# A change to a kernel

A Trainium2 kernel in raw Bass. Each change is traced through the code before it is run; then its result is given, and at the end why.

## The inputs

From the reference program:

~~~python
kernel_name = 'mk_adaln_d1_jaxref_r8_2c10f5'
~~~

The reference program's inputs, by name, type and shape:

~~~text
L0_attn_hidden_states: float32 [16, 256, 128]
L0_attn_Wq: float32 [256, 128]
L0_attn_Wk: float32 [256, 128]
L0_attn_Wv: float32 [128, 128]
L0_attn_Wo: float32 [128, 128]
L0_ffn_Ws: float32 [128, 8]
L0_ffn_bs: float32 [8]
L0_ffn_W1: float32 [8, 128, 512]
L0_ffn_b1: float32 [8, 512]
L0_ffn_W2: float32 [8, 512, 128]
L0_ffn_b2: float32 [8, 128]
L0_c: float32 [16, 128]
L0_wmod: float32 [128, 768]
~~~

## The kernel

This version passes the check below. Parts that the changes do not touch are left out, as marked.

~~~python
import concourse.bass as bass
from concourse import mybir
from contextlib import ExitStack
def adaln_block_kernel(
    nc: bass.Bass,
    x: bass.AP,
    wqk: bass.AP,
    wv: bass.AP,
    wo: bass.AP,
    ws: bass.AP,
    bs: bass.AP,
    w1: bass.AP,
# ... lines 13 to 18 left out
):
# ... lines 20 to 27 left out
    P = 128
    NTOK, D = x.shape
    NB = c.shape[0]
    SEQ = NTOK // NB
    NT = NTOK // P
# ... lines 33 to 36 left out
    UTOK = UT * P
    UNITS = NT // UT
    BK = 64
    NE = ws.shape[1]
    F = w1.shape[2]
    FC = F // P
    CAP = NTOK // NE
    CT = CAP // P
    EPS_LN = 1e-5
    EPS_DEN = 2e-12
    CORE = 2 * D + NE
    ROW = CORE + D
# ... lines 49 to 54 stand in the diff
    NA = NT - 2 * UT
    NODD = NACT // 64
    SHIFTS = [27, 24, 21, 18, 15, 12, 9, 6, 3, 0]
    COL0, COL3, COL1 = 0, 256, 320
    WH = 260
    W2 = 132
    rows = nc.dram_tensor("token_rows", (NTOK, ROW), fp32).ap()
    modrow = nc.dram_tensor("mod_rows", (4, NB * D), fp32).ap()
    ctx = ExitStack()
    with ctx:
        def sb(name, shape, dt):
            return ctx.enter_context(nc.sbuf_tensor(name, shape, dt))
        def sem(name):
            return ctx.enter_context(nc.semaphore(name))
        xall = sb("xall", [P, NT, D], fp32)
# ... lines 70 to 76 left out
        ident = sb("ident", [P, P], fp32)
# ... lines 78 to 91 left out
        area = sb("area", [P, 4, 16, UTOK], bf16)
        area_f = area[:, :, :, :].rearrange("p a h t -> p (a h t)").bitcast(fp32)
        HALF = 2 * 16 * UTOK // 2
        q_sb = [[area_f[:, (2 * p + g) * UTOK:(2 * p + g + 1) * UTOK] for g in range(2)] for p in range(2)]
        k_bd = [[area_f[:, 4 * UTOK + (2 * p + g) * 2 * UTOK:4 * UTOK + (2 * p + g + 1) * 2 * UTOK]
                 .rearrange("p (b a k) -> p b a k", b=UTOK // BK, a=2) for g in range(2)] for p in range(2)]
        wmod_sb = area_f[:, HALF:HALF + 6 * D]
        taken = [HALF + 6 * D]
        def small(n):
            at = taken[0]
            taken[0] += n * D
            v = area_f[0:NB, at:at + n * D]
# ... lines 104 to 106 left out
        iota_i = area_f[:, taken[0]:taken[0] + CT + CAP].bitcast(i32)
        own2 = area_f[:, taken[0] + CT + CAP:taken[0] + CT + CAP + P].rearrange("p (h e c) -> p h e c", h=2, e=NE)
        area_b = area[:, :, :, :].rearrange("p a h t -> p (a h t)")
        p_all = area_f[:, 0:NTOK // 2]
        p_odd = area_f[:, NTOK // 2:NTOK // 2 + NACT]
        pr_rep = area_f[:, NTOK:NTOK + NTOK // 2].rearrange("p (t e c) -> p t e c", t=NT, e=NE)
        hits0 = area_b[:, 4 * NTOK - NTOK // 2:4 * NTOK - NTOK // 2 + (NT - NA) * NE * NC]\
            .rearrange("p (t c) -> p t c", c=NC)
        hits = area_b[:, 4 * NTOK - NTOK // 2:4 * NTOK]
        signs = area_b[:, 3 * NTOK:3 * NTOK + NACT]
        xg = [area_f[:, HALF + n * CT * ROW:HALF + (n + 1) * CT * ROW].rearrange("p (j r) -> p j r", j=CT)
              for n in range(NXG - 1)]
        xg.append(area_f[:, 0:CT * ROW].rearrange("p (j r) -> p j r", j=CT))
        at = NTOK // 2
        g_sb = area_f[:, at:at + FC * CAP].rearrange("p (k s) -> p k s", k=FC)
        at += FC * CAP
        x_t = [area_f[:, at + n * CAP:at + (n + 1) * CAP] for n in range(2)]
        at += 2 * CAP
        o_b = area_f[:, at:at + CT * D].rearrange("p (j d) -> p j d", j=CT)
        w1_sb = xall[:, :, :].rearrange("p t d -> p (t d)").rearrange("p (e f) -> p e f", e=NE)
        w2_sb = modb[:, 0:2, :, :].rearrange("p a b d -> p (a b d)").rearrange("p (e k d) -> p e k d", e=NE, k=FC)
# ... lines 128 to 135 stand in the diff
        csum = sb("csum", [P, 4], fp32)
        xc1 = sb("xc1", [P, UT, D], fp32)
        row_i = sb("row_i", [P, 1], i32)
        eps_at = sb("eps_at", [P, 2], fp32)
        y_t = [sb(f"y_t{b}", [P, SEQ // 32, 2, 32], fp32) for b in range(2)]
        y_s = sb("y_s", [P, 2 * SEQ // 32, 32], fp32)
        rec = sb("rec", [P, 2 * SEQ // 32, 2], fp32)
        y_n = sb("y_n", [P, 2 * SEQ // 32, 2, HD], fp32)
        y_d = [sb(f"y_d{b}", [P, SEQ], fp32) for b in range(2)]
        gated = sb("gated", [P, 2, D], fp32)
        x1 = [sb(f"x1_{b}", [P, 2, D], fp32) for b in range(2)]
        stats2 = sb("stats2", [P, 2, 6], fp32)
# ... lines 148 to 161 left out
        lg = sb("lg", [P, NE, NT], fp32)
# ... lines 163 to 165 left out
        mx = sb("mx", [P, NT], fp32)
        sh = sb("sh", [P, NE, NT], fp32)
        ex = sb("ex", [P, NE, NT], fp32)
        sm = sb("sm", [P, NT], fp32)
        rsm = sb("rsm", [P, NT], fp32)
        pr = sb("pr", [P, NE, NT], fp32)
        pr_te = sb("pr_te", [P, NT, NE], fp32)
        cand0 = sb("cand0", [P, NC], i32)
        cnt = sb("cnt", [P, 1], fp16)
        cnt_s = sb("cnt_s", [P, 1], fp16)
        reached = sb("reached", [P, NE * NC], fp32)
# ... lines 177 to 180 left out
        digits = sb("digits", [P, len(SHIFTS)], i32)
        part_i = sb("part_i", [P, 1], i32)
        fold = sb("fold", [P, NE * NC], fp16)
        fold_s = sb("fold_s", [P, NE * NC], fp16)
        own = sb("own", [P, NE * NC], fp32)
# ... lines 186 to 190 left out
        after = sb("after", [P, P], bf16)
        slot = sb("slot", [P, CT], fp32)
        slot_i = sb("slot_i", [P, CAP], mybir.dt.int16)
        pick = sb("pick", [P, 2, 4, 2 * NT + 1], bf16)
        pick_t = sb("pick_t", [P, 4, P], bf16)
        at_block = sb("at_block", [P, 1], i32)
        block_first = sb("block_first", [P, 1], fp32)
        n_tile = sb("n_tile", [P, 2, 2], bf16)
        first = sb("first", [P, 2, 2], fp32)
        begun = sb("begun", [P, 4, CAP], bf16)
        low = sb("low", [P, 2, CT, P], bf16)
        inside = sb("inside", [P, NE, CT], fp32)
        idx = sb("idx", [P, NE, CT], i32)
        o_sb = [sb(f"o_sb{n}", [P, CT, D], fp32) for n in range(NOB)]
        ps = ctx.enter_context(nc.psum_tensor("ps", [P, 8, 512], fp32))
# ... lines 206 to 208 left out
        PRE_BANK, NUM_BANK, FIRST_BANK = [2, 5], [0, 7], [1, 4]
# ... lines 210 to 227 left out
        s_of = sem("first_expert_weighted")
# ... lines 229 to 302 left out
        s_ex = sem("exp_ready")
        s_pr = sem("probs_ready")
        s_pte = sem("probs_by_token")
        s_pro = sem("probs_stored")
        s_podd = sem("probs_odd_ready")
        s_pall = sem("probs_second_half_ready")
        s_pex = sem("probs_first_half_ready")
        s_cnt = sem("counted")
        s_h0 = sem("late_tokens_compared")
        s_cns = sem("signs_summed")
        s_tot = sem("totals_psum")
        s_rch = sem("reached_counted")
# ... lines 315 to 320 stand in the diff
        s_bf = sem("block_first_step")
        s_ntp = sem("tile_counts_psum")
        s_ptk = sem("pick_t_psum")
        s_nt = sem("tile_counts_ready")
        s_pkt = sem("pick_t_ready")
        s_fp = sem("first_psum")
        s_first = sem("first_ready")
        s_beg = sem("begun_ready")
        s_sl = sem("slots_psum")
        s_in = sem("inside_ready")
        s_idx = sem("index_ready")
        s_sl0 = sem("first_column_psum")
        s_in0 = sem("first_column_inside")
# ... lines 334 to 344 stand in the diff
        s_g = sem("gelu_ready")
        s_op = sem("expert_psum")
        s_ob = sem("expert_biased")
        s_o = sem("expert_ready")
        s_sc = sem("scattered")
        NX = 3
        def wait(eng, s, v):
            if isinstance(v, int) and v <= 0:
                return
            eng.wait_ge(s, v)
        def units(eng, unit):
            unit(0, 0, True, False)
# ... lines 357 to 367 left out
        def _(eng):
# ... lines 369 to 379 left out
            eng.dma_start(bs_sb[:, :], bs.unsqueeze(0).broadcast_to([P, NE])).then_inc(s_wb, 16)
            eng.wait_ge(s_x, 16)
            for n in range(NX - 1):
                t0, t1 = (2 * UT + k * (NT - 2 * UT) // (NX - 1) for k in (n, n + 1))
# ... lines 384 to 389 left out
            for n, t in enumerate((ga_sb, cb_sb, sb_sb)):
                eng.dma_start(t[:, :, :].rearrange("p b d -> p (b d)"),
                              modrow[n, :].unsqueeze(0).broadcast_to([P, NB * D])).then_inc(s_bc, 16)
# ... lines 393 to 406 left out
            def store_gate(v, bb):
                b = v * 2 + bb
                eng.dma_start(rows[bass.ds(b * SEQ, SEQ), D:2 * D],
                              modrow[3, bass.ds(b * D, D)].unsqueeze(0).broadcast_to([SEQ, D])).then_inc(s_gbrow, 16)
            def copy_x1(v, bb):
                b = v * 2 + bb
                eng.wait_ge(s_x1o[bb], 16 * v + 32)
                eng.dma_start(rows[bass.ds(b * SEQ, SEQ), CORE:ROW], out[bass.ds(b * SEQ, SEQ), :]).then_inc(s_x1r, 16)
# ... lines 415 to 438 left out
        def _(eng):
# ... lines 440 to 442 left out
            nc.gpsimd.memset(ident[:, :], 0.0).then_inc(s_k0, 1)
# ... lines 444 to 452 left out
            nc.gpsimd.affine_select(out=ident[:, :], in_=ident[:, :], compare_op=ALU.not_equal, fill=1.0,
# ... lines 454 to 458 left out
            eng.dma_start(b2_sb[:, :, :].rearrange("p e d -> p (e d)"),
                          b2.rearrange("e d -> (e d)").unsqueeze(0).broadcast_to([P, NE * D])).then_inc(s_bias, 16)
            def routing_constants():
# ... lines 462 to 467 left out
                nc.gpsimd.memset(pick_t[:, :, P - 1:P], 1.0).then_inc(s_cb, 1)
                eng.wait_ge(s_cb, 1)
                nc.gpsimd.affine_select(out=own2[:, :, :, :], in_=own2[:, :, :, :], compare_op=ALU.is_ge, fill=0.0,
                                        base=0, pattern=[[-NE * NC, 2], [-NC, NE], [0, NC]], channel_multiplier=1)
# ... lines 472 to 477 left out
                nc.gpsimd.affine_select(out=sel[:, :], in_=sel[:, :], compare_op=ALU.not_equal, fill=1.0, base=0,
                                        pattern=[[-NC, NE]], channel_multiplier=1)
                nc.gpsimd.iota(part_i[:, :], pattern=[[0, 1]], base=0, channel_multiplier=1)
                nc.gpsimd.iota(iota_i[:, 0:CT], pattern=[[P, CT]], base=0, channel_multiplier=1)
                nc.gpsimd.iota(iota_i[:, CT:CT + CAP], pattern=[[1, CAP]], base=0, channel_multiplier=0).then_inc(s_ci, 1)
                eng.wait_ge(s_ci, 1)
                nc.gpsimd.affine_select(out=own2[:, :, :, :], in_=own2[:, :, :, :], compare_op=ALU.is_ge, fill=0.0,
                                        base=NC - 1, pattern=[[NE * NC, 2], [NC, NE], [0, NC]], channel_multiplier=-1)
# ... lines 486 to 488 left out
                nc.gpsimd.tensor_copy(slot_i[:, :], iota_i[:, CT:CT + CAP]).then_inc(s_ci, 1)
                eng.wait_ge(s_ci, 2)
                nc.gpsimd.tensor_tensor(own[:, :].rearrange("p (e c) -> p e c", e=NE), own2[:, 0, :, :], own2[:, 1, :, :],
                                        ALU.add)
                nc.gpsimd.tensor_tensor(fold[:, :], ident[:, 0:P // 2], ident[:, P // 2:P], ALU.add).then_inc(s_ci, 1)
                eng.wait_ge(s_ci, 3)
                nc.gpsimd.tensor_scalar(fold_s[:, :], fold[:, :], -0.5, None, ALU.mult)
                nc.gpsimd.affine_select(out=before32[:, :], in_=blk32[:, :], compare_op=ALU.is_gt, fill=0.0, base=0,
                                        pattern=[[1, P]], channel_multiplier=-1).then_inc(s_cb, 1)
            def rstd(n, s_mo, s_ve, s_rs, mom, vare, rs):
# ... lines 499 to 501 left out
                nc.gpsimd.tensor_scalar(vare, mom[:, :, 1], EPS_LN, None, ALU.add).then_inc(s_ve, 1)
# ... lines 503 to 508 left out
            def residual_add(v, bb):
# ... lines 510 to 512 left out
                nc.gpsimd.tensor_tensor(x1[bb][:, :, :], gated[:, :, :], xall[:, bass.ds(t0, 2), :], ALU.add)\
                    .then_inc(s_x1, 1)
            def modulate2(v, bb):
# ... lines 516 to 519 left out
                nc.gpsimd.tensor_tensor(h2c[:, :, :], xn2[:, :, :],
                                        cb_sb[:, bass.ds(b, 1), :].broadcast_to([P, 2, D]), ALU.mult).then_inc(s_h2c, 1)
                eng.wait_ge(s_h2c, n + 2)
                nc.gpsimd.tensor_tensor(h2[bb][:, :, :], h2c[:, :, :],
                                        sb_sb[:, bass.ds(b, 1), :].broadcast_to([P, 2, D]), ALU.add).then_inc(s_h2, 1)
            def normalise1(u, par):
                eng.wait_ge(s_rs1, u + 1)
                wait(eng, s_htp, u)
                per_token = lambda t: t.unsqueeze(2).broadcast_to([P, UT, D])
# ... lines 529 to 531 left out
                k = nc.gpsimd.tensor_tensor(xn1[:, :, :], xc1[:, :, :], per_token(rstd1[par][:, :]), ALU.mult)
# ... lines 533 to 555 left out
            nc.gpsimd.tensor_tensor(sh[:, :, 0:NA], lg[:, :, 0:NA], mx[:, 0:NA].unsqueeze(1).broadcast_to([P, NE, NA]),
                                    ALU.subtract).then_inc(s_sha, 1)
            eng.wait_ge(s_exa, 1)
            nc.gpsimd.tensor_tensor(pair4[:, :, :], ex[:, 0:4, 0:NA], ex[:, 4:8, 0:NA], ALU.add).then_inc(s_sma, 1)
            eng.wait_ge(s_sma, 1)
            nc.gpsimd.tensor_tensor(pair2[:, :, :], pair4[:, 0:2, :], pair4[:, 2:4, :], ALU.add).then_inc(s_sma, 1)
            eng.wait_ge(s_sma, 2)
            nc.gpsimd.tensor_tensor(sm[:, 0:NA], pair2[:, 0, :], pair2[:, 1, :], ALU.add).then_inc(s_sma, 1)
            residual_add(v, 0)
            eng.wait_ge(s_rsa, 1)
            nc.gpsimd.tensor_tensor(pr[:, :, 0:NA], ex[:, :, 0:NA], rsm[:, 0:NA].unsqueeze(1).broadcast_to([P, NE, NA]),
                                    ALU.mult).then_inc(s_pra, 1)
            rstd2_of(v, 0)
            eng.wait_ge(s_mol, 1)
            nc.gpsimd.tensor_scalar(last_vare[:, :], last_mom[:, :, 1], EPS_LN, None, ALU.add).then_inc(s_vel, 1)
            eng.wait_ge(s_vel, 1)
            nc.gpsimd.tensor_tensor(last_rstd[:, :], last_vare[:, :], half_neg[:, 0:2], ALU.pow).then_inc(s_rsl, 1)
            def gather(e, j0=0, j1=CT):
                if j0 == 0 and e >= NXG:
                    eng.wait_ge(s_o, CT * (e - NXG + 1))
                for j in range(j0, j1):
                    if j == j0 and (e or j):
                        eng.wait_ge(s_idx, e + 1)
                    eng.indirect_dma_start(out=xg[e % NXG][:, j, :], out_offset=None, in_=rows[:, :],
                                           in_offset=bass.IndirectOffsetOnAxis(ap=idx[:, e, j:j + 1].bitcast(u32), axis=0))\
                       .then_inc(s_xh[j // 2] if e == NE - 1 else s_xg[e % NXG], 16)
            def scatter(e):
                if e:
                    eng.wait_ge(s_sc, 16 * CT * e)
                for j in range(CT):
                    eng.wait_ge(s_o, CT * e + j + 1)
# ... lines 587 to 593 stand in the diff
                eng.wait_ge(s_x1o[bb], 16 * UNITS + 16)
                eng.wait_ge(s_h2o[bb], 16 * UNITS + 16)
            eng.wait_ge(s_gbrow, 16 * 2 * UNITS)
            eng.wait_ge(s_x1r, 16 * 2 * UNITS)
            eng.wait_ge(s_pro, 16)
            gather(0, 0, 1)
            gather(0, 1, CT)
            gather(1)
            gather(2)
            gather(3, 0, 2)
            scatter(0)
            gather(3, 2, 4)
# ... lines 606 to 621 left out
        def _(eng):
# ... lines 623 to 626 left out
            for p in range(2):
                k = nc.scalar.activation(v_bd[p][:, :, :, :].rearrange("p j r d -> p (j r d)")
                                         .rearrange("p (a b) -> p a b", b=P),
                                         ones_f[:, :].unsqueeze(1).broadcast_to([P, 16, P]), ACT.Copy, scale=0.0)
# ... lines 631 to 648 left out
            def v_copies(u, par):
                eng.wait_ge(s_vp, u + 1)
                for rows_of, at in ((slice(BK, P), HD + 1), (slice(0, BK), 0)):
                    k = nc.scalar.activation(v_bd[par][rows_of, :, :, at:at + HD].rearrange("p j r d -> p (j r) d"),
# ... lines 653 to 704 left out
            def repeat(t0, t1, of):
                return nc.scalar.activation(pr_rep[:, t0:t1, :, :],
                                            of[:, :, t0:t1].rearrange("p e t -> p t e").unsqueeze(3)
                                            .broadcast_to([P, t1 - t0, NE, NC]), ACT.Copy)
# ... lines 709 to 724 left out
            nc.scalar.activation(ex[:, :, NA:NT], sh[:, :, NA:NT], ACT.Exp).then_inc(s_ex, 1)
            def count_signs(n):
                eng.wait_ge(s_bs, n + 2)
# ... lines 728 to 734 left out
            for n in range(1, len(SHIFTS) - 1):
                count_signs(n)
                if n == 1:
                    eng.wait_ge(s_pr, 1)
                    nc.scalar.activation(pr_te[:, NA:NT, :].rearrange("p t e -> p e t"), pr[:, :, NA:NT], ACT.Copy).then_inc(s_pte, 1)
                    eng.wait_ge(s_pte, 1)
                    with nc.allow_non_contiguous_dma(reason="eight probabilities a token"):
                        eng.dma_start(rows[:, 2 * D:CORE].rearrange("(t p) e -> p t e", p=P), pr_te[:, :, :]).then_inc(s_pro, 16)
# ... lines 743 to 747 left out
            for h in range(2):
# ... lines 749 to 751 left out
                nc.scalar.activation(pick_t[:, h:4:2, 0:P - 1],
# ... lines 753 to 755 left out
            for n, (e, j0, j1) in enumerate(PIECES):
# ... lines 757 to 761 left out
        def _(eng):
# ... lines 763 to 765 left out
            nc.vector.tensor_scalar(c_den[:, :], c_exp[:, :], 1.0, None, ALU.add).then_inc(s_mv, 1)
# ... lines 767 to 769 left out
            nc.vector.tensor_tensor(c_silu[:, :], c_sb[:, :], c_sig[:, :], ALU.mult).then_inc(s_mv, 1)
# ... lines 771 to 782 left out
            def k_copy(u, par):
# ... lines 784 to 786 left out
                for h in range(2):
                    k = nc.vector.tensor_scalar(k_bd[par][1][:, :, h, :], src, head_m[:, h:h + 1], None, ALU.mult)
                k.then_inc(s_k[1], 1)
            def mask_first(u, qd, bb):
                eng.wait_ge(s_sq, 6 * u + 3 * qd + bb + 2)
                w = wgt[bb]
                m2 = mask[:, :, :].rearrange("p a q -> p (a q)").unsqueeze(1).broadcast_to([P, 4, 2 * BK])
                m1 = mask[:, 0:1, :].broadcast_to([P, 4, BK])
                d = w[:, :, 1, 0:2 * BK]
                nc.vector.scalar_tensor_tensor(d, d, 1.0, m2, ALU.add, ALU.mult)
                d = w[:, :, 0, 0:BK]
                nc.vector.scalar_tensor_tensor(d, d, 1.0, m1, ALU.add, ALU.mult).then_inc(s_mk, 1)
            def mask_2(u, qd):
                eng.wait_ge(s_sq, 6 * u + 3 * qd + 1)
                d = wgt2[qd][:, :, :, 0:BK].rearrange("p c b q -> p (c b) q")
                nc.vector.scalar_tensor_tensor(d, d, 1.0, mask[:, 0:1, :].broadcast_to([P, 8, BK]), ALU.add, ALU.mult)\
                    .then_inc(s_mk, 1)
            def y_out(Q, bb, qd):
                eng.wait_ge(s_pv, Q + 1)
                nc.vector.tensor_scalar(csum[:, 1:4], ps[:, B_PV, SEQ:SEQ + 3], csum[:, 0:1], None, ALU.add).then_inc(s_cs, 1)
                eng.wait_ge(s_cs, Q + 1)
                nc.vector.tensor_tensor(y_t[bb][:, :, qd, :].rearrange("p (i s) k -> p i s k", s=2),
                                        ps[:, B_PV, 0:SEQ].rearrange("p (i s k) -> p i s k", s=2, k=32),
                                        csum[:, :].unsqueeze(2).unsqueeze(3).broadcast_to([P, 4, 2, 32]), ALU.add)\
                    .then_inc(s_yt, 1)
            def y_norm(v, bb):
# ... lines 813 to 819 left out
                nc.vector.tensor_tensor(y_n[:, :, :, :],
                                        y_s[:, :, 0:2 * HD + 2].rearrange("p g (a d) -> p g a d", a=2)[:, :, :, 0:HD],
                                        rec[:, :, :].unsqueeze(3).broadcast_to([P, 2 * SEQ // 32, 2, HD]), ALU.mult)\
# ... lines 823 to 826 left out
            def gate(v, bb, bank=B_PO):
                eng.wait_ge(s_at, 2 * v + bb + 1)
                eng.wait_ge(s_x1, 2 * v + bb + 1)
                nc.vector.tensor_tensor(gated[:, :, :], ps[:, bank, SEQ:2 * SEQ].rearrange("p (t d) -> p t d", t=2),
                                        ga_sb[:, bass.ds(v * 2 + bb, 1), :].broadcast_to([P, 2, D]), ALU.mult)\
# ... lines 832 to 846 left out
            def normalise2(v, bb):
# ... lines 848 to 850 left out
                for t in range(2):
                    k = nc.vector.tensor_scalar(xn2[:, t, :], x1[bb][:, t, :], mom2[:, t, 0:1], rstd2[:, t:t + 1],
                                                ALU.subtract, ALU.mult)
                k.then_inc(s_xn2, 1)
            def last_residual(v):
                eng.wait_ge(s_x1o[1], 16 * v + 16)
                eng.wait_ge(s_ga, 2 * v + 2)
                nc.vector.tensor_tensor(x1[1][:, :, :], gated[:, :, :], xall[:, v * UT + 2:v * UT + 4, :], ALU.add)\
                    .then_inc(s_x1l, 1)
            def last_modulate(v):
# ... lines 861 to 863 left out
                nc.vector.tensor_tensor(y_n2, last_xn2[:, :, :], cb_sb[:, b:b + 1, :].broadcast_to([P, 2, D]), ALU.mult)\
                    .then_inc(s_h2cl, 1)
                eng.wait_ge(s_h2cl, 1)
                nc.vector.tensor_tensor(h2[1][:, :, :], y_n2, sb_sb[:, b:b + 1, :].broadcast_to([P, 2, D]), ALU.add)\
                    .then_inc(s_h2l, 1)
            def logits(v, bb, bank=B_PO):
                swapped = isinstance(v, int) and v == UNITS - 1
                eng.wait_ge(s_lgp, 2 * v + (2 - bb if swapped else bb + 1))
                nc.vector.tensor_tensor(lg[:, :, bass.ds(v * UT + 2 * bb, 2)],
                                        ps[:, bank, SEQ:SEQ + 2 * NE].rearrange("p (t e) -> p e t", t=2),
                                        bs_sb[:, :].unsqueeze(2).broadcast_to([P, NE, 2]), ALU.add).then_inc(s_lg, 1)
# ... lines 875 to 879 left out
            nc.vector.tensor_scalar(ca_t[:, :], ps[:, 0, NB:2 * NB], 1.0, None, ALU.add)
            nc.vector.tensor_copy(sa_t[:, :], ps[:, 0, 2 * NB:3 * NB]).then_inc(s_mv, 1)
            eng.wait_ge(s_hi, 1)
            nc.vector.tensor_scalar(head_odd[:, :], head_i[:, :], FD, None, ALU.bitwise_and).then_inc(s_hm, 1)
            eng.wait_ge(s_hm, 1)
            nc.vector.tensor_scalar(head_m[:, 1:2], head_odd[:, :], 1.0 / FD, None, ALU.mult).then_inc(s_hm, 1)
            eng.wait_ge(s_hm, 2)
            nc.vector.tensor_scalar(head_m[:, 0:1], head_m[:, 1:2], -1.0, 1.0, ALU.mult, ALU.add).then_inc(s_hm, 1)
            nc.vector.tensor_scalar(row_i[:, :], head_i[:, :], 31, None, ALU.bitwise_and).then_inc(s_hm, 1)
            eng.wait_ge(s_hm, 4)
            nc.vector.tensor_scalar(eps_at[:, 0:1], row_i[:, :], HD, EPS_DEN, ALU.is_equal, ALU.mult)
            nc.vector.tensor_scalar(eps_at[:, 1:2], row_i[:, :], 2 * HD + 1, EPS_DEN, ALU.is_equal, ALU.mult).then_inc(s_hm, 1)
            eng.wait_ge(s_hm, 5)
            nc.vector.tensor_tensor(csum[:, 0:1], eps_at[:, 0:1], eps_at[:, 1:2], ALU.add).then_inc(s_hm, 1)
            eng.wait_ge(s_rs1, 1)
            for t in range(UT):
                k = nc.vector.tensor_scalar(xn1[:, t, :], xall[:, t, :], mom1[0][:, t, 0:1], rstd1[0][:, t:t + 1],
                                            ALU.subtract, ALU.mult)
# ... lines 898 to 909 left out
            for h in range(2):
                k = nc.vector.tensor_scalar(k_bd[0][0][:, :, h, :], ps[:, B_FR, :].rearrange("p (b k) -> p b k", k=BK),
                                            head_m[:, h:h + 1], None, ALU.mult)
# ... lines 913 to 918 left out
            def gates():
                eng.wait_ge(s_mv, 6)
                g = mod_sb[:, 2:6:3, :]
                nc.vector.tensor_scalar(g_sign[:, :, :], g, 0.0, 2.0, ALU.is_ge, ALU.mult)
                nc.vector.scalar_tensor_tensor(g_mag[:, :, :], g, -1.0, g, ALU.mult, ALU.max).then_inc(s_mv, 1)
# ... lines 924 to 926 left out
                nc.vector.scalar_tensor_tensor(modout[:, 0:4:3, :], g_sign[:, :, :], 1.0, g_mag[:, :, :],
                                               ALU.subtract, ALU.mult)
                nc.vector.tensor_scalar(modout[:, 1, :], mod_sb[:, 4, :], 1.0, None, ALU.add)
# ... lines 930 to 1002 left out
            eng.wait_ge(s_h2o[0], 16 * v + 16)
            eng.wait_ge(s_xn2, 2 * v + 1)
            nc.vector.tensor_tensor(h2c[:, :, :], xn2[:, :, :], cb_sb[:, 2 * v:2 * v + 1, :].broadcast_to([P, 2, D]), ALU.mult)\
                .then_inc(s_h2c, 1)
            eng.wait_ge(s_rsl, 1)
            for t in range(2):
                k = nc.vector.tensor_scalar(last_xn2[:, t, :], x1[1][:, t, :], last_mom[:, t, 0:1], last_rstd[:, t:t + 1],
                                            ALU.subtract, ALU.mult)
            k.then_inc(s_xnl, 1)
            last_modulate(v)
            eng.wait_ge(s_h2c, 2 * v + 2)
# ... lines 1014 to 1032 stand in the diff
            def count_from(c0, c1, n):
                eng.wait_ge(s_bs, n + 2)
                with nc.allow_low_precision(reason="whole numbers up to 2048 are exact in float16"):
                    nc.vector.tensor_scalar(hits[:, c0:c1], p_all[:, c0:c1], base[:, 1:2].bitcast(fp32), 0.0, ALU.is_ge, ALU.add,
                                            accum_out=cnt[:, :]).then_inc(s_cnt, 1)
            eng.wait_ge(s_pall, 1)
            count_from(NACT, NACT + 512, 0)
            logits(v, 1, T_BANK)
            logits(v, 0)
            done = [0]
            def link(ins):
                done[0] += 1
                ins.then_inc(s_r, 1)
                eng.wait_ge(s_r, done[0])
            eng.wait_ge(s_lg, 2 * UNITS + 1)
# ... lines 1048 to 1053 stand in the diff
            nc.vector.tensor_tensor(pr[:, :, NA:NT], ex[:, :, NA:NT], rsm[:, NA:NT].unsqueeze(1).broadcast_to([P, NE, NT - NA]),
                                    ALU.mult).then_inc(s_pr, 1)
            eng.wait_ge(s_pr, 1)
            for n in range(2):
                t0 = NA + n * UT
                nc.vector.tensor_copy(pr_rep[:, t0:t0 + UT, :, :],
                                      pr[:, :, t0:t0 + UT].rearrange("p e t -> p t e").unsqueeze(3)
                                      .broadcast_to([P, UT, NE, NC])).then_inc(s_repl, 1)
            eng.wait_ge(s_repl, 2)
            eng.wait_ge(s_h0, 1)
# ... lines 1064 to 1069 stand in the diff
                    eng.wait_ge(s_pall, 2)
                if last:
                    eng.wait_ge(s_pex, 2)
                if n:
                    count_from(0 if last else NACT, 2 * NACT, n)
                summed = shift >= 9
                if summed:
                    nc.vector.tensor_scalar(next_base[:, 0:1], base[:, 0:1], -2.0 ** shift, None, ALU.add)
                    nc.vector.scalar_tensor_tensor(next_base[:, 1:2], base[:, 0:1], -2.0 ** shift,
                                                   digits[:, n + 1:n + 2], ALU.add, ALU.add).then_inc(s_nb, 1)
# ... lines 1080 to 1085 stand in the diff
                eng.wait_ge(s_rch, n + 1)
                if summed:
                    eng.wait_ge(s_nb, n + 1)
                    nc.vector.scalar_tensor_tensor(base[:, :], steps_up[:, :].broadcast_to([P, 2]), 2.0 ** shift,
                                                   next_base[:, :], ALU.mult, ALU.add).then_inc(s_bs, 1)
                    continue
                nc.vector.tensor_scalar(delta[:, :], steps_up[:, :], -1.0, 2.0 ** shift, ALU.add, ALU.mult)\
                    .then_inc(s_dl, 1)
                eng.wait_ge(s_dl, n - sum(t >= 9 for t in SHIFTS) + 1)
                if last:
                    nc.vector.tensor_tensor(base[:, 0:1], base[:, 0:1], delta[:, :], ALU.bitwise_or).then_inc(s_bs, 1)
                else:
                    nc.vector.tensor_tensor(base[:, :], next_base[:, :], delta[:, :].broadcast_to([P, 2]),
                                            ALU.bitwise_or).then_inc(s_bs, 1)
            eng.wait_ge(s_bs, len(SHIFTS) + 2)
            nc.vector.tensor_scalar(thr_sel[:, :], sel[:, :], base[:, 0:1].bitcast(fp32), None, ALU.mult)\
                .then_inc(s_ts, 1)
            eng.wait_ge(s_thp, 1)
            for h in range(2):
                thr_b = ps[:, 4, 64 + 4 * h:68 + 4 * h].unsqueeze(2).broadcast_to([P, 4, NT])
                nc.vector.tensor_tensor(pick[:, h, :, 1:NT + 1], pr[:, 4 * h:4 * h + 4, :], thr_b, ALU.is_gt)
                nc.vector.tensor_tensor(pick[:, h, :, NT + 1:2 * NT + 1], pr[:, 4 * h:4 * h + 4, :], thr_b, ALU.is_equal)\
# ... lines 1108 to 1115 left out
            def count_inside(e, j0=0, j1=CT):
# ... lines 1117 to 1121 left out
                for j in range(j0, j1):
                    k = nc.vector.tensor_scalar(low[:, e % 2, j, 0:P - 1], ps[:, bank, j * P:(j + 1) * P - 1],
                                                slot[:, j:j + 1], -float(P), ALU.is_le, ALU.add,
# ... lines 1125 to 1129 left out
                nc.vector.tensor_copy(x_t[n % 2][:, j0 * P:j1 * P], ps[:, 6 + n % 2, j0 * P:j1 * P]).then_inc(s_xt, 1)
            count_inside(0, 0, 1)
            eng.wait_ge(s_in0, 1)
            nc.vector.scalar_tensor_tensor(idx[:, 0, 0:1], ps[:, SLOT_BANK[4], P - 1:P], float(P), inside[:, 0, 0:1],
                                           ALU.mult, ALU.add).then_inc(s_idx0, 1)
            count_inside(0, 1, CT)
            for e in range(NE):
                if 0 < e < NE - 1:
                    count_inside(e + 1)
                j0 = 0 if e else 1
                eng.wait_ge(s_in, e + 1)
                nc.vector.scalar_tensor_tensor(idx[:, e, j0:], ps[:, SLOT_BANK[e], (j0 + 1) * P - 1:512:P], float(P),
# ... lines 1142 to 1169 stand in the diff
                    if e:
                        eng.wait_ge(s_o, c - CT + 1)
# ... lines 1172 to 1183 stand in the diff
        @block.tensor
        def _(eng):
            mm = nc.tensor.matmul
            tr = nc.tensor.transpose
            def to_h_t(u):
                eng.wait_ge(s_xn1, u + 1)
                wait(eng, s_q, 2 * u)
                for t in range(UT):
                    k = tr(ps[:, B_FR, t * P:(t + 1) * P], xn1[:, t, :], ident[:, :])
                k.then_inc(s_htp, 1)
            def project_q(u, g):
                eng.wait_ge(s_ht, u + 1)
# ... lines 1196 to 1199 left out
                mm(ps[:, B_FR if g else B_F2, :], wqk_sb[:, 2 * g, :], h_t[:, :], start=True, stop=True)\
                    .then_inc(s_qp, 1)
            def project_k(u, g):
# ... lines 1203 to 1205 left out
                mm(ps[:, B_F2 if g else B_FR, :], wqk_sb[:, 2 * g + 1, :], h_t[:, :], start=True, stop=True)\
                    .then_inc(s_kp, 1)
            def project_v(u):
                eng.wait_ge(s_q, 2 * u + 1)
                for j in range(UTOK // BK):
                    for hh in range(2):
                        k = mm(ps[BK * hh:BK * hh + BK, B_F2, j * BK:(j + 1) * BK], h_t[:, j * BK:(j + 1) * BK],
                               wv_sb[:, hh, :], start=True, stop=True)
                k.then_inc(s_vp, 1)
            def score(par, qd, bb, key, cc, col):
                t0 = bb * SEQ
                r = slice(2 * FD * cc, 2 * FD * cc + 2 * FD)
                return mm(ps[:, cc, col:col + SEQ - key * BK],
# ... lines 1219 to 1234 left out
            def weighted(u, par, qd, bb):
# ... lines 1236 to 1240 left out
                for j in range(4):
                    for cc in range(4):
                        k = mm(ps[32 * cc:32 * cc + 32, B_PV, j * BK:SEQ + (3 if j < 3 else 0)],
# ... lines 1244 to 1246 left out
            def project_out(v, bb, bank=B_PO):
# ... lines 1248 to 1252 left out
                for t in range(2):
                    k = mm(ps[:, bank, SEQ + t * P:SEQ + (t + 1) * P], y_d[bb][:, t * P:(t + 1) * P], wo_sb[:, :],
                           start=True, stop=True)
                k.then_inc(s_at, 1)
            def to_h2_t(v, bb, last=False):
# ... lines 1258 to 1265 left out
                for t in range(2):
                    k = tr(ps[:, bank, t * P:(t + 1) * P], h2[bb][:, t, :], ident[:, :])
                k.then_inc(s_h2pl if last and bb else s_h2p, 1)
            def route(v, bb, bank=B_PO):
# ... lines 1270 to 1274 left out
                for t in range(2):
                    k = mm(ps[:, bank, SEQ + t * NE:SEQ + (t + 1) * NE], h_now[:, t * P:(t + 1) * P], ws_sb[:, :],
                           start=True, stop=True)
                k.then_inc(s_lgp, 1)
            def keep_warm(n):
                for i in range(n):
                    mm(ps[:, B_PV, 0:P], wqk_sb[:, 0, :], wqk_sb[:, 1, :], start=True, stop=True)
            def by_candidate(i):
                return tr(ps[:, i // 4, i % 4 * P:(i % 4 + 1) * P],
                          pr_rep[:, 2 * i:2 * i + 2, :, :].rearrange("p t e c -> p (t e c)"), ident[:, :])
            def keep_busy(n):
                for i in range(n):
                    mm(ps[:, B_PV, :], begun[:, 0, 0:P], begun[:, 0, :], start=True, stop=True)
# ... lines 1288 to 1291 left out
            tr(ps[:, 0, 0:NB], c_silu[:, :], ident[0:NB, 0:NB]).then_inc(s_mt, 1)
            eng.wait_ge(s_mv, 4)
            eng.wait_ge(s_wm, 16)
            mm(ps[:, 0, NB:2 * NB], wmod_sb[:, D:2 * D], c_t[:, :], start=True, stop=True)
            mm(ps[:, 0, 2 * NB:3 * NB], wmod_sb[:, 0:D], c_t[:, :], start=True, stop=True).then_inc(s_mt, 1)
# ... lines 1297 to 1304 left out
            def unit(u, par, first, last):
# ... lines 1306 to 1310 left out
                if first:
                    mm(ps[0:NB, B_PO, :], c_t[:, :], wmod_sb[:, 0:512], start=True, stop=True)
                    mm(ps[0:NB, B_PV, 0:256], c_t[:, :], wmod_sb[:, 512:768], start=True, stop=True).then_inc(s_mt, 1)
# ... lines 1314 to 1320 left out
                if not first:
                    weighted(v, 1 - par, 1, 1)
# ... lines 1323 to 1326 left out
                weighted(u, par, 0, 0)
# ... lines 1328 to 1335 left out
                weighted(u, par, 0, 1)
# ... lines 1337 to 1345 left out
                weighted(u, par, 1, 0)
# ... lines 1347 to 1350 left out
            weighted(v, 1, 1, 1)
# ... lines 1352 to 1402 left out
            for n in range(len(SHIFTS)):
                last = n == len(SHIFTS) - 1
                if not last:
                    eng.wait_ge(s_cns, n + 1)
                    mm(ps[:, 4, 0:NE * NC], cnt_s[:, 0:1].broadcast_to([P, P]), fold_s[:, :], start=True, stop=False)
                eng.wait_ge(s_cnt, n + 1)
                k = mm(ps[:, 4, 0:NE * NC], cnt[:, 0:1].broadcast_to([P, P]), fold[:, :], start=last, stop=(n > 0))
                if n == 0:
                    eng.wait_ge(s_h0, 2)
                    for t in range(NT - NA):
                        k = mm(ps[:, 4, 0:NE * NC], upto[:, P - 1:P].broadcast_to([P, P]),
                               hits0[:, t * NE:(t + 1) * NE, :].rearrange("p e c -> p (e c)"), start=False, stop=(t == NT - NA - 1))
# ... lines 1415 to 1421 left out
            mm(ps[:, 4, 64:64 + NE], ones_f[:, :], thr_sel[:, :], start=True, stop=True).then_inc(s_thp, 1)
            eng.wait_ge(s_bf, 3)
            for h in range(2):
                eng.wait_ge(s_pick, h + 1)
                for a in range(2):
                    for q in range(4):
                        k = mm(ps[32 * q:32 * q + 32, NUM_BANK[h], a:a + 1], pick[:, h, q, 1 + 32 * a:33 + 32 * a],
                               upto[:, P - 1:P], start=True, stop=True)
                k.then_inc(s_ntp, 1)
                for a in range(2):
                    for q in range(4):
                        at = ps[32 * q:32 * q + 32, PRE_BANK[h], a * P:(a + 1) * P]
                        mm(at, pick[:, h, q, 1 + 32 * a:33 + 32 * a], upto[:, :], start=True, stop=False)
                        k = mm(at, pick[:, h, q, 32 * a:32 + 32 * a], after[:, :], start=False, stop=True)
                k.then_inc(s_ptk, 1)
                eng.wait_ge(s_nt, h + 1)
                at = FIRST_BANK[h]
                mm(ps[:, at, 0:2], before32[:, :], n_tile[:, h, :], start=True, stop=False, skip_group_check=True)
                mm(ps[:, at, 1:2], blk32[:, :], n_tile[:, h, 0:1], start=False, stop=True, skip_group_check=True)\
                    .then_inc(s_fp, 1)
            for h in range(2):
# ... lines 1443 to 1446 left out
                for j in range(CT):
                    for a in range(2):
                        for q in range(4):
                            g = 2 * a + h
                            bank = SLOT_BANK[4 if h == j == q == 0 else 4 * h + q]
                            k = mm(ps[:, bank, j * P:(j + 1) * P],
                                   begun[32 * q:32 * q + 32, g, j * P:(j + 1) * P],
                                   pick_t[32 * q:32 * q + 32, g, :], start=(a == 0), stop=(a == 1))
                    if h == 0 and j == 0:
                        k.then_inc(s_sl0, 1)
                k.then_inc(s_sl, 1)
            eng.wait_ge(s_wf, 16 * (1 + NE))
            def to_x_t(n):
                e, j0, j1 = PIECES[n]
                if e == NE - 1:
                    eng.wait_ge(s_xh[j0 // 2], 32)
# ... lines 1463 to 1484 stand in the diff
                    else:
                        eng.wait_ge(s_idx, k + 2)
                    mm(ps[:, k, j0 * P:j1 * P], w1_sb[:, e, k * P:(k + 1) * P], x_t[n % 2][:, j0 * P:j1 * P],
# ... lines 1488 to 1499 stand in the diff
                    eng.wait_ge(s_idx, NE)
                for j in range(j0, j1):
                    if CT * e + j >= 2:
                        eng.wait_ge(s_ob, CT * e + j - 1)
                    for k in range(FC):
                        last = mm(ps[:, 4 + j % 2, j * P:(j + 1) * P], g_sb[:, k, j * P:(j + 1) * P], w2_sb[:, e, k, :],
                                  start=(k == 0), stop=(k == FC - 1))
                    last.then_inc(s_op, 1)
                if LATE <= n + 1 < len(PIECES):
                    to_x_t(n + 1)
def kernel(L0_attn_hidden_states, L0_attn_Wq, L0_attn_Wk, L0_attn_Wv, L0_attn_Wo, L0_ffn_Ws, L0_ffn_bs, L0_ffn_W1,
           L0_ffn_b1, L0_ffn_W2, L0_ffn_b2, L0_c, L0_wmod):
# ... lines 1512 to 1539 left out
~~~

## The check

Each version is built for the chip and then run in the instruction-level simulator with its race detector on. The run must end, and the outputs must be finite and agree with the reference within bounds. A version can fail by a data race, a semaphore race, a deadlock, NaN or inf, wrong values, a read of memory that it has not written, or a refusal by the build. The simulator fills memory that was never written with NaN and refuses most reads of bytes that still belong to an earlier tile.

## Change 1, to the kernel above

~~~diff
--- before.py
+++ after.py
@@ -49,6 +49,7 @@
     NC = 8
     NXG = 5
     NOB = 3
+    NPLAIN = 3
     PIECES = [(e, 0, CT) for e in range(NE - 1)] + [(NE - 1, 0, 2), (NE - 1, 2, CT)]
     LATE = NXG + 1
     NACT = 1024
@@ -128,8 +129,11 @@
         v_bd = [sb(f"v_bd{p}", [P, UTOK // BK, PAIRS, 32], fp32) for p in range(2)]
         wgt = [sb(f"wgt{p}", [P, 4, 2, WH], fp32) for p in range(2)]
         wgt2 = [sb(f"wgt2{p}", [P, 4, 2, W2], fp32) for p in range(2)]
-        same = area_f[:, at + CT * D:at + CT * D + CT * CAP].rearrange("p (j s) -> p j s", j=CT)
-        idx_f = sb("idx_f", [P, 2, CT], fp32)
+        at += CT * D
+        same = area_f[:, at:at + NPLAIN * CT * CAP].rearrange("p (i j s) -> p i j s", i=NPLAIN, j=CT)
+        at += NPLAIN * CT * CAP
+        w_out = area_f[:, at:at + NPLAIN * CT * D].rearrange("p (i j d) -> p i j d", i=NPLAIN, j=CT)
+        idx_f = sb("idx_f", [P, NPLAIN + 1, CT], fp32)
         head_i = sb("head_i", [P, 1], i32)
         head_odd = sb("head_odd", [P, 1], i32)
         head_m = sb("head_m", [P, 2], fp32)
@@ -315,6 +319,7 @@
         s_nb = sem("next_base_ready")
         s_dl = sem("delta_ready")
         s_bs = sem("base_ready")
+        s_dg = sem("digits_ready")
         s_ts = sem("threshold_selected")
         s_thp = sem("threshold_psum")
         s_pick = sem("picked")
@@ -334,11 +339,11 @@
         s_idx0 = sem("first_column_index")
         s_xg = [sem(f"gathered{n}") for n in range(NXG)]
         s_xh = [sem(f"last_rows{n}") for n in range(2)]
-        s_if = sem("first_indices_in_float")
-        s_row = sem("second_indices_in_rows")
+        s_if = sem("indices_in_float")
+        s_row = sem("indices_in_rows")
         s_same = sem("same_tokens_marked")
-        s_mg = sem("first_outputs_by_second_slot")
-        s_xm = sem("second_base_ready")
+        s_mg = sem("former_outputs_by_slot")
+        s_xm = sem("x1_and_former_outputs_ready")
         s_xtp = sem("x_t_psum")
         s_xt = sem("x_t_ready")
         s_h1 = sem("hidden_psum")
@@ -587,7 +592,7 @@
                     eng.indirect_dma_start(out=out[:, :],
                                            out_offset=bass.IndirectOffsetOnAxis(ap=idx[:, e, j:j + 1].bitcast(u32), axis=0),
                                            in_=o_sb[e % NOB][:, j, :], in_offset=None,
-                                           compute_op=ALU.add if e > 1 else ALU.bypass)\
+                                           compute_op=ALU.add if e > NPLAIN else ALU.bypass)\
                        .then_inc(s_sc, 16)
             eng.wait_ge(s_idx0, 1)
             for bb in range(2):
@@ -1014,19 +1019,12 @@
             nc.vector.tensor_tensor(h2[0][:, :, :], h2c[:, :, :], sb_sb[:, 2 * v:2 * v + 1, :].broadcast_to([P, 2, D]), ALU.add)\
                 .then_inc(s_h2, 1)
             eng.wait_ge(s_cb, 2)
-            for n, shift in enumerate(SHIFTS):
-                k = nc.vector.tensor_scalar(digits[:, n:n + 1], part_i[:, :], NC - 1, shift, ALU.bitwise_and,
-                                        ALU.logical_shift_left)
-            k.then_inc(s_bs, 1)
+            def digit(n):
+                return nc.vector.tensor_scalar(digits[:, n:n + 1], part_i[:, :], NC - 1, SHIFTS[n], ALU.bitwise_and,
+                                               ALU.logical_shift_left)
+            digit(0).then_inc(s_bs, 1)
             nc.vector.tensor_scalar(cand0[:, :], iota_i[:, CT:CT + NC], SHIFTS[0], None, ALU.logical_shift_left)\
                 .then_inc(s_h0, 1)
-            nc.vector.tensor_scalar(at_block[:, :], part_i[:, :], 31, None, ALU.bitwise_and).then_inc(s_bf, 1)
-            eng.wait_ge(s_bf, 1)
-            nc.vector.tensor_scalar(block_first[:, :], at_block[:, :], 0.0, -float(NT), ALU.is_equal, ALU.mult)\
-                .then_inc(s_bf, 1)
-            eng.wait_ge(s_bf, 2)
-            nc.vector.tensor_scalar(pick_t[:, 2:4, P - 1:P], block_first[:, :].unsqueeze(1).broadcast_to([P, 2, 1]), 1.0, None,
-                                    ALU.add).then_inc(s_bf, 1)
             eng.wait_ge(s_bs, 1)
             nc.vector.memset(base[:, 0:1], 0)
             nc.vector.tensor_copy(base[:, 1:2], digits[:, 0:1]).then_inc(s_bs, 1)
@@ -1048,6 +1046,9 @@
             link(nc.vector.tensor_reduce(mx[:, NA:NT], lg[:, :, NA:NT].rearrange("p e t -> p t e"), AX.X, ALU.max))
             nc.vector.tensor_tensor(sh[:, :, NA:NT], lg[:, :, NA:NT], mx[:, NA:NT].unsqueeze(1).broadcast_to([P, NE, NT - NA]),
                                     ALU.subtract).then_inc(s_sh, 1)
+            for n in range(1, len(SHIFTS)):
+                k = digit(n)
+            k.then_inc(s_dg, 1)
             eng.wait_ge(s_ex, 1)
             link(nc.vector.tensor_reduce(sm[:, NA:NT], ex[:, :, NA:NT].rearrange("p e t -> p t e"), AX.X, ALU.add))
             link(nc.vector.reciprocal(rsm[:, NA:NT], sm[:, NA:NT]))
@@ -1064,6 +1065,7 @@
             nc.vector.tensor_tensor(hits0, pr_rep[:, NA:NT, :, :].rearrange("p t e c -> p (t e) c"),
                                     cand0[:, :].bitcast(fp32).unsqueeze(1).broadcast_to([P, (NT - NA) * NE, NC]),
                                     ALU.is_ge).then_inc(s_h0, 1)
+            eng.wait_ge(s_dg, 1)
             for n, shift in enumerate(SHIFTS):
                 last = n == len(SHIFTS) - 1
                 if n == 1:
@@ -1080,6 +1082,14 @@
                 elif not last:
                     nc.vector.tensor_copy(next_base[:, 0:1], base[:, 0:1])
                     nc.vector.tensor_tensor(next_base[:, 1:2], base[:, 0:1], digits[:, n + 1:n + 2], ALU.bitwise_or)
+                if n == 0:
+                    nc.vector.tensor_scalar(at_block[:, :], part_i[:, :], 31, None, ALU.bitwise_and).then_inc(s_bf, 1)
+                    eng.wait_ge(s_bf, 1)
+                    nc.vector.tensor_scalar(block_first[:, :], at_block[:, :], 0.0, -float(NT), ALU.is_equal, ALU.mult)\
+                        .then_inc(s_bf, 1)
+                    eng.wait_ge(s_bf, 2)
+                    nc.vector.tensor_scalar(pick_t[:, 2:4, P - 1:P], block_first[:, :].unsqueeze(1).broadcast_to([P, 2, 1]), 1.0, None,
+                                            ALU.add).then_inc(s_bf, 1)
                 eng.wait_ge(s_tot, n + 1)
                 nc.vector.scalar_tensor_tensor(reached[:, :], ps[:, 4, 0:NE * NC], float(CAP if last else CAP - NACT),
                                                own[:, :], ALU.is_ge, ALU.mult, accum_out=steps_up[:, :])                    .then_inc(s_rch, 1)
@@ -1142,28 +1152,29 @@
                                                inside[:, e, j0:], ALU.mult, ALU.add).then_inc(s_idx, 1)
                 if e == 0:
                     count_inside(1)
-                if e == 1:
-                    eng.wait_ge(s_idx, 2)
-                    nc.vector.tensor_copy(idx_f[:, :, :], idx[:, 0:2, :]).then_inc(s_if, 1)
                 if e == 5:
                     x_copy(0)
-            eng.wait_ge(s_row, 1)
-            for j in range(CT):
-                k = nc.vector.tensor_scalar(same[:, j, :], ps[:, 7, :], idx_f[:, 0, j:j + 1], None, ALU.is_equal)
-            k.then_inc(s_same, 1)
+            eng.wait_ge(s_idx, NPLAIN + 1)
+            nc.vector.tensor_copy(idx_f[:, :, :], idx[:, 0:NPLAIN + 1, :]).then_inc(s_if, 1)
             eng.wait_ge(s_bias, 32)
             for n, (e, j0, j1) in enumerate(PIECES):
+                if 1 <= e <= NPLAIN:
+                    eng.wait_ge(s_row, e)
+                    for i in range(e):
+                        for j in range(CT):
+                            k = nc.vector.tensor_scalar(same[:, i, j, :], ps[:, 6 + e % 2, :], idx_f[:, i, j:j + 1], None,
+                                                        ALU.is_equal)
+                    k.then_inc(s_same, 1)
                 if n + 1 < LATE:
                     x_copy(n + 1)
                 if e >= NOB:
                     eng.wait_ge(s_sc, 16 * CT * (e - NOB + 1))
                 g = xg[e % NXG]
-                if e == 1:
-                    eng.wait_ge(s_mg, 1)
+                if 1 <= e <= NPLAIN:
+                    eng.wait_ge(s_mg, e)
                     nc.vector.tensor_tensor(g[:, :, CORE:ROW], g[:, :, CORE:ROW],
-                                            ps[:, 7, :].rearrange("p (j d) -> p j d", j=CT), ALU.add).then_inc(s_xm, 1)
-                    eng.wait_ge(s_xm, 1)
-                weighted_into = o_sb[2] if e == 0 else o_sb[e % NOB]
+                                            ps[:, 6 + e % 2, :].rearrange("p (j d) -> p j d", j=CT), ALU.add).then_inc(s_xm, 1)
+                    eng.wait_ge(s_xm, e)
                 for j in range(j0, j1):
                     c = CT * e + j
                     eng.wait_ge(s_op, c + 1)
@@ -1172,12 +1183,13 @@
                     nc.vector.tensor_tensor(o_b[:, j, :], ps[:, 4 + j % 2, j * P:(j + 1) * P], b2_sb[:, e, :], ALU.add)\
                         .then_inc(s_ob, 1)
                     eng.wait_ge(s_ob, c + 1)
-                    nc.vector.scalar_tensor_tensor(weighted_into[:, j, :], o_b[:, j, :],
+                    weighted = w_out[:, e, j, :] if e < NPLAIN else o_sb[e % NOB][:, j, :]
+                    nc.vector.scalar_tensor_tensor(weighted, o_b[:, j, :],
                                                    g[:, j, 2 * D + e:2 * D + e + 1], g[:, j, D:2 * D],
-                                                   ALU.mult, ALU.mult).then_inc(s_o if e > 1 else s_of, 1)
-                    if e < 2:
+                                                   ALU.mult, ALU.mult).then_inc(s_of if e <= NPLAIN else s_o, 1)
+                    if e <= NPLAIN:
                         eng.wait_ge(s_of, c + 1)
-                        nc.vector.tensor_tensor(o_sb[e][:, j, :], weighted_into[:, j, :], g[:, j, CORE:ROW], ALU.add)\
+                        nc.vector.tensor_tensor(o_sb[e % NOB][:, j, :], weighted, g[:, j, CORE:ROW], ALU.add)\
                             .then_inc(s_o, 1)
                 if LATE <= n + 1 < len(PIECES):
                     x_copy(n + 1)
@@ -1463,22 +1475,24 @@
                 else:
                     eng.wait_ge(s_xg[e % NXG], 16 * CT * (e // NXG + 1))
                 if n == 1:
-                    eng.wait_ge(s_same, 1)
-                if n == 3:
-                    eng.wait_ge(s_xm, 1)
+                    eng.wait_ge(s_idx, 6)
+                if 3 <= n <= NPLAIN + 2:
+                    eng.wait_ge(s_xm, n - 2)
                 if n >= 2:
                     eng.wait_ge(s_xt, n - 1)
                 for j in range(j0, j1):
                     k = tr(ps[:, 6 + n % 2, j * P:(j + 1) * P], xg[e % NXG][:, j, 0:D], ident[:, :])
                 k.then_inc(s_xtp, 1)
             to_x_t(0)
-            eng.wait_ge(s_idx, 6)
-            eng.wait_ge(s_if, 1)
-            for j in range(CT):
-                k = mm(ps[:, 7, j * P:(j + 1) * P], idx_f[:, 1, j:j + 1].broadcast_to([P, P]), ident[:, :], start=True, stop=True)
-            k.then_inc(s_row, 1)
             for n, (e, j0, j1) in enumerate(PIECES):
                 eng.wait_ge(s_xt, n + 1)
+                if 1 <= e <= NPLAIN:
+                    if e == 1:
+                        eng.wait_ge(s_if, 1)
+                    for j in range(CT):
+                        k = mm(ps[:, 6 + e % 2, j * P:(j + 1) * P], idx_f[:, e, j:j + 1].broadcast_to([P, P]), ident[:, :],
+                               start=True, stop=True)
+                    k.then_inc(s_row, 1)
                 for k in range(FC):
                     if n:
                         eng.wait_ge(s_g, FC * (n - 1) + k + 1)
@@ -1488,12 +1502,14 @@
                        start=True, stop=True).then_inc(s_h1, 1)
                 if n + 1 < LATE:
                     to_x_t(n + 1)
-                if n == 1:
-                    eng.wait_ge(s_of, CT)
+                if 1 <= e <= NPLAIN:
+                    eng.wait_ge(s_same, e)
+                    eng.wait_ge(s_of, CT * e)
                     for j in range(CT):
-                        for i in range(CT):
-                            k = mm(ps[:, 7, j * P:(j + 1) * P], same[:, i, j * P:(j + 1) * P], o_sb[2][:, i, :],
-                                   start=(i == 0), stop=(i == CT - 1))
+                        for i in range(e):
+                            for q in range(CT):
+                                k = mm(ps[:, 6 + e % 2, j * P:(j + 1) * P], same[:, i, q, j * P:(j + 1) * P], w_out[:, i, q, :],
+                                       start=(i == q == 0), stop=(i == e - 1 and q == CT - 1))
                     k.then_inc(s_mg, 1)
                 eng.wait_ge(s_g, FC * n + FC)
                 if n == 0:
~~~

### Trace

1. The hunks in order.
   - Constants: NPLAIN = 3.
   - Area views: `same` becomes three planes, `w_out` is new behind it, `idx_f` becomes [P, 4, CT].
   - Semaphores: `s_dg` is added, four are relabelled.
   - Scatter: accumulate only for e > 3.
   - Vector constants: `digits` column 0 stays early; the block_first chain leaves.
   - After `sh`: columns 1 to 9 of `digits`, then `s_dg`; a wait on `s_dg` before the digit loop.
   - Loop n == 0: the block_first chain with `s_bf` re-enters.
   - Vector expert loop: `same` per expert, merge from bank 6 + e%2, `w_out` in place of o_sb[2].
   - PE: waits in `to_x_t`, row matmuls and merge matmuls per expert on banks 6 and 7.

2. Sizes. `mm(..., wqk_sb[:, 2 * g, :], h_t[:, :])` fills a whole 512-column bank, and `UT` transposes of P columns fit one bank, so UT = 4 and UTOK = 512. `wmod_sb[:, 512:768]` ends a 6*D range, so D = 128. The 4 + 4 split of `ex` gives NE = 8. `same` compares a 512-wide bank against CAP columns, so CAP = 512, CT = 4, NTOK = 4096, NT = 32. `w1_sb` lays NT*D = 4096 over 8 experts, so F = 512 and FC = 4. CORE = 264, ROW = 392.

3. Area map, in fp32 elements per partition. `area` is 4*16*512 bf16, which is 16384 fp32, and HALF = 8192.
   - xg[0] 8192–9760, xg[1] 9760–11328, xg[2] 11328–12896, xg[3] 12896–14464, xg[4] 0–1568 (CT*ROW = 1568).
   - `at` starts at 2048: g_sb 2048–4096, x_t 4096–5120, o_b 5120–5632.
   - Old `same`: 5632–7680, below HALF.
   - New `same`: 3*4*512 = 6144 elements, 5632–11776. Planes: [0] 5632–7680, [1] 7680–9728, [2] 9728–11776.
   - `w_out`: w_out[0] 11776–12288, w_out[1] 12288–12800, w_out[2] 12800–13312.
   The slice stays inside 16384, so nothing is out of bounds, but planes 1 and 2 and all of `w_out` lie in the gathered rows. Question: does anything keep the lifetimes apart?

4. w_out[0] against xg[2]. xg[2][:, 1, :] is 11720–12112 and xg[2][:, 2, :] is 12112–12504. `w_out[:, 0, 0, :]` is 11776–11904, inside row tile j = 1. The writer at e = 0 is Vector: `weighted = w_out[:, e, j, :] if e < NPLAIN`. The other writer is the DMA of `gather(2)`, issued by GpSimd after `eng.wait_ge(s_idx, e + 1)`, that is 3, and finishing into `s_xg[2]`.

5. Edges into Vector's e = 0 write. It follows `x_copy(0)`, `x_copy(1)`, `s_op` at 1 and `s_ob` at 1. On PE, the expert matmuls at n = 0 follow `to_x_t(1)`, whose gather wait is `s_xg[1]`, 64. The first wait on `s_xg[2]` is in `to_x_t(2)`, called at n = 1. That call comes after the e = 0 second-layer matmuls in PE program order. GpSimd's completion of gather(1) says nothing of gather(2): the Trainium skill, in DMA: Bandwidth & Descriptors, states that only the full completion semaphore shows that data has landed and that DMAs on one queue are not ordered. So two writes to 11776–11904 have no order between them.

6. The left-out lines could add a wait inside `x_copy` (1125–1129). Those lines belong to code that both versions share, and the printed Vector lines of e = 0 need no xg[2]. The PE hunk prints the general gather wait as `16 * CT * (e // NXG + 1)` on the piece's own buffer. No printed line supplies the edge.

7. Even with the order gather, then Vector, the value fails. `to_x_t(2)` transposes `xg[e % NXG][:, j, 0:D]`; for j = 1 that is 11720–11848, partly replaced by weighted outputs. In the other order w_out[0] is replaced by rows before the merge matmul reads it. Also, at e = 2 `same` plane 1 covers xg[0] while gather(5) refills xg[0] after `s_o` at 4, with no edge. Plane 2 at e = 3 covers xg[1]; w_out[2] straddles xg[2] and xg[3].

8. Digit move. `digits` reads only `part_i`, which GpSimd wrote before `s_cb` 2, and Vector waited for that. Column 0 is followed by `s_bs` 1, then the base copy gives `s_bs` 2, as the `n + 2` counts need. Columns 1 to 9 are first read at n = 0 in `next_base`, after `eng.wait_ge(s_dg, 1)`. Closed.

9. block_first chain. Its three increments are still made once each, with waits at 1 and 2. PE first uses the values behind `eng.wait_ge(s_bf, 3)`, after the digit loop. `pick_t[:, 2:4, P - 1:P]` follows the memset before `s_cb` 1; ScalarE writes 0:P − 1 only. Closed.

10. Banks 6 and 7. At e = 1 the row matmul writes bank 7 after `s_xt` 2, so x_t(1) has been copied out. `to_x_t(2)` uses bank 6; `to_x_t(3)` on bank 7 waits `s_xm` 1. At e = 2 bank 6 is taken after `s_xt` 3 and `to_x_t(4)` waits `s_xm` 2; at e = 3, bank 7 after `s_xt` 4 and `to_x_t(5)` waits `s_xm` 3. PE's overwrite of the row matmul by the merge waits `s_same` e. Each merge group runs start to stop column block by column block, so no open group is cleared.

11. Deadlock question. Vector at e = 1 waits `s_row` 1 (PE at n = 1 after `s_xt` 2), marks `same`, then `x_copy(2)` needs `to_x_t(2)`, which PE issues before it waits `s_same`. `s_of` at 4*e is complete after expert e − 1. `s_xm` 1 precedes what PE needs at n = 2. The same pattern holds for e = 2 and 3. No cycle.

12. `idx_f` copies rows 0 to 3 after `s_idx` 4; PE reads rows 1 to 3 after `s_if` 1. `s_o` still counts one per column: e ≤ 3 through the second add, later through the product. o_sb[0] is reused at e = 3 after `s_sc` 64. `idx_f` grows 32 bytes. Nothing fails here.

13. Weighing. The unordered overlap of w_out[0] with gather(2) into xg[2] comes first, at expert 0, and is independent of schedule as a missing order. Wrong values would follow if the detector did not stop the run. The forecast is a data race in SBUF.

Verdict before the run: it fails with a data race (chance of passing: 3 in 100).

### Result

The version failed with a data race.

~~~text
RaceCondition: Single-core race (core 0)
WRITE(area) without proper synchronization with prior op WRITE(area) that updates gathered2 to 32, but this WRITE only waited on gathered2 >= 0. The prior op is SDMA packets on SWDGE queue 0 (qPoolDynamic) engines 0,1,2,3,4,5,6,7,8,9,10,11,12,13,14,15 (#11 on engine 0).
Prior Instruction I-775 :  PL DMACopy out=[dt.float32@area_set+11720:[[16384, 128], [1, 392]]] in=[dt.float32@token_rows_set:[[392, 4096], [1, 392]], dt.uint32@idx_set+9:[[32, 128], [1, 1]], R[Pool_last_index_773]] queue=qPoolDynamic mode=Copy oob_is_err=True cce_op=AluOpType.bypass single_packet=False ant_dge_precooked=False  update:S[gathered2]+=16
Current Instruction I-2611 : DVE TensorScalarPtr wait:S[expert_biased]>=1 out=[dt.float32@area_set+11776:[[16384, 128], [1, 128]]] in=[dt.float32@area_set+5120:[[16384, 128], [1, 128]], dt.float32@area_set+8448:[[16384, 128], [1, 1]], dt.float32@area_set+8320:[[16384, 128], [1, 128]]] op0=AluOpType.mult reverse0=False op1=AluOpType.mult reverse1=False apply_transpose=False is_tensor_scalar_addr=False is_scalar_tensor_tensor=True is_tensor_tensor_scan=False negate_second_output=False  update:S[first_expert_weighted]++1
~~~

## Trying a fix

Steps 4 and 5 of the trace found this fault. The prior write at 11720, updating gathered2, is row tile 1 of xg[2]; the current write at 11776 is `w_out[:, 0, 0, :]`. Step 7's overlaps of `same` planes 1 and 2 need the same separation from gathered rows.

~~~diff
--- before.py
+++ after.py
@@ -131,6 +131,8 @@
         wgt2 = [sb(f"wgt2{p}", [P, 4, 2, W2], fp32) for p in range(2)]
         at += CT * D
-        same = area_f[:, at:at + NPLAIN * CT * CAP].rearrange("p (i j s) -> p i j s", i=NPLAIN, j=CT)
-        at += NPLAIN * CT * CAP
+        same = [area_f[:, at:at + CT * CAP].rearrange("p (j s) -> p j s", j=CT)]
+        for plane in v_bd:
+            same.append(plane[:, :, :, :].rearrange("p j r d -> p (j r d)").rearrange("p (j s) -> p j s", j=CT))
+        at = HALF + (NXG - 1) * CT * ROW
         w_out = area_f[:, at:at + NPLAIN * CT * D].rearrange("p (i j d) -> p i j d", i=NPLAIN, j=CT)
         idx_f = sb("idx_f", [P, NPLAIN + 1, CT], fp32)
@@ -1163,5 +1165,5 @@
                     for i in range(e):
                         for j in range(CT):
-                            k = nc.vector.tensor_scalar(same[:, i, j, :], ps[:, 6 + e % 2, :], idx_f[:, i, j:j + 1], None,
+                            k = nc.vector.tensor_scalar(same[i][:, j, :], ps[:, 6 + e % 2, :], idx_f[:, i, j:j + 1], None,
                                                         ALU.is_equal)
                     k.then_inc(s_same, 1)
@@ -1509,5 +1511,5 @@
                         for i in range(e):
                             for q in range(CT):
-                                k = mm(ps[:, 6 + e % 2, j * P:(j + 1) * P], same[:, i, q, j * P:(j + 1) * P], w_out[:, i, q, :],
+                                k = mm(ps[:, 6 + e % 2, j * P:(j + 1) * P], same[i][:, q, j * P:(j + 1) * P], w_out[:, i, q, :],
                                        start=(i == q == 0), stop=(i == e - 1 and q == CT - 1))
                     k.then_inc(s_mg, 1)
~~~

Plane 0 keeps 5632–7680; planes 1 and 2 take the two 2048-element `v_bd` buffers, whose attention reads precede PE's `s_row` increments. `w_out` takes 14464–16000, behind xg[3] and inside 16384. No allocation grows. The bank and semaphore orders of steps 10 and 11 stand. The remaining risk is a left-out line that aliases `v_bd` or the area's tail with data still live in the expert loop, or a second fault hidden by the race. Chance of passing: 85 in 100.

The patched version passed the check.

The run confirms that the printed moves clear the race and that values agree; the patched version was not run on a chip. It cures the fault: no wait is added, and `NPLAIN = 3` and all three merges stay. Moving `same` planes 1 and 2 was not tested apart from moving `w_out`. That nothing live aliases `v_bd` or the area's tail was a guess at left-out lines, named as a risk; the pass supports it. No further place needs mending.

## Why change 1 failed

Two writers of the same bytes need an order between them. Where a gather writes first, the other writer must be ordered after its data has landed, which its full count shows; where the gather writes second, it must be issued after the other write is complete. The later write must also come only after the last read of the earlier data. The rule comes from the code and the Trainium skill's DMA page. Before the change the saved outputs went to `o_sb[2]`, a separate buffer, and `same` ended at 7680, below HALF.

A chip would be harmed: in one order expert 2's gate columns (11848–11976 for j = 1) are overwritten, in the other the saved outputs are.

The trace in hindsight. Steps 3 to 5 decided it: the area map, the overlap of `w_out[0]` with `xg[2]` tile j = 1, and the missing wait. Step 3 is false in "planes 1 and 2 and all of `w_out` lie in the gathered rows": plane 1 is 7680–9728, and its first 512 elements lie below HALF = 8192. Step 7 is false in "plane 1 covers xg[0]": it ends at 9728, 32 short of 9760. Step 5's "the expert matmuls at n = 0 follow `to_x_t(1)`" holds for the second layer only: the first-layer ones are issued before that call, which does not change the missing wait. Step 6 rested on left-out lines of `x_copy`; the message's gathered2 >= 0 settles that no wait on `s_xg[2]` stood there. The further overlaps of step 7 (planes 1 and 2, `w_out[2]`) follow from the arithmetic, but no run reported them, and the place where gather(5) is issued stands in left-out lines; the patched version has none of them. Its pass with three merges agrees with steps 8 to 12, which found nothing else at fault.

To carry over. When a change adds, moves or enlarges views carved by offset from one shared buffer, add up each view's end and compare it with every other view alive at that time, here the gather targets whose DMAs may still be in flight.
